# A change to a kernel

A Trainium2 kernel in raw Bass. Each change is traced through the code before it is run; then its result is given, and at the end why.

## The inputs

From the reference program:

~~~python
kernel_name = 'mk_decoder_postln_d2_seqx_r8_ca2f4a'
~~~

The reference program's inputs, by name, type and shape:

~~~text
x: float32 [4, 512, 128]
ctx_1024: float32 [4, 154, 128]
mask_Bx1xS2_if1: int32 [4, 1, 154]
mask_1x1xSxS2_ik0: int32 [1, 1, 512, 154]
L0_attn_qkv_w: float32 [384, 128]
L0_attn_qkv_b: float32 [384]
L0_attn_out_w: float32 [128, 128]
L0_attn_out_b: float32 [128]
L0_xattn_Wq: float32 [128, 128]
L0_xattn_bq: float32 [128]
L0_xattn_Wkv: float32 [128, 256]
L0_xattn_bkv: float32 [256]
L0_xattn_Wout: float32 [128, 128]
L0_xattn_bout: float32 [128]
L0_ffn_gamma_x: float32 [128]
L0_ffn_gamma_slot: float32 [128]
L0_ffn_slot_embeds: float32 [8, 64, 128]
L0_ffn_w1: float32 [128, 512]
L0_ffn_w2: float32 [512, 128]
L1_attn_Wq: float32 [128, 1024]
L1_attn_bq: float32 [1024]
L1_attn_Wk: float32 [128, 1024]
L1_attn_bk: float32 [1024]
L1_attn_Wv: float32 [128, 1024]
L1_attn_bv: float32 [1024]
L1_attn_Wproj: float32 [1024, 128]
L1_attn_bproj: float32 [128]
L1_attn_wq_feat: float32 [64, 32]
L1_attn_wk_feat: float32 [64, 32]
L1_xattn_Wq: float32 [128, 128]
L1_xattn_bq: float32 [128]
L1_xattn_Wk: float32 [128, 128]
L1_xattn_bk: float32 [128]
L1_xattn_Wv: float32 [128, 128]
L1_xattn_bv: float32 [128]
L1_xattn_Wo: float32 [128, 128]
L1_xattn_bo: float32 [128]
L1_ffn_in_proj_w: float32 [4, 384, 128]
L1_ffn_in_proj_b: float32 [4, 384]
L1_ffn_out_proj_w: float32 [4, 128, 128]
L1_ffn_out_proj_b: float32 [4, 128]
L1_ffn_ln1_w: float32 [4, 128]
L1_ffn_ln1_b: float32 [4, 128]
L1_ffn_lin1_w: float32 [4, 512, 128]
L1_ffn_lin1_b: float32 [4, 512]
L1_ffn_lin2_w: float32 [4, 128, 512]
L1_ffn_lin2_b: float32 [4, 128]
L1_ffn_ln2_w: float32 [4, 128]
L1_ffn_ln2_b: float32 [4, 128]
L1_ffn_gate_w: float32 [4, 128]
L1_ffn_gate_b: float32 [4]
~~~

## The kernel

This version passes the check below. Parts that the changes do not touch are left out, as marked.

~~~python
from contextlib import ExitStack
import concourse.bass as bass
from concourse import mybir
F32 = mybir.dt.float32
F16 = mybir.dt.float16
I32 = mybir.dt.int32
U32 = mybir.dt.uint32
ALU = mybir.AluOpType
ACT = mybir.ActivationFunctionType
AX = mybir.AxisListType
B, S, D = 4, 512, 128
H, DH = 16, 8
NG, GH = 4, 4
P = 128
# ... lines 15 to 23 stand in the diff
BIG = 60000.0
FH = 16
FD, FF = 64, 32
# ... lines 27 to 37 left out
class Attention:
    def __init__(self, name, kind, before, nk, wq, wk, wv, wo, bq, bk, bv, scale):
        self.name, self.kind, self.nk, self.before = name, kind, nk, before
        self.self_keys = kind in ("causal", "self")
        self.has_max = kind != "causal"
# ... lines 43 to 47 left out
        self.bq, self.bk, self.bv, self.scale, self.k_scale = bq, bk, bv, scale, 1.0
# ... lines 49 to 65 left out
    def place_select(self, i):
        if not self.has_max:
            return at(f"{self.name} select", 0.2 + 0.1 * i)
        return at(f"{self.name} select", 0.4 + 0.3 * i) if i < 2 else at(f"{self.name} max", 0.1 * i - 0.15)
# ... lines 70 to 79 left out
        for _, what, n in self.start():
# ... lines 81 to 83 left out
        for G in range(NG):
            for tile in range(self.tiles):
                steps = [("max", n) for n in self.steps_beside(G, tile)]
                out += steps[0:1] + [("select", i) for i in self.select_beside(G, tile)]
                out += [("score", G * self.tiles + tile)] + steps[1:]
                out += [("out", G - 1)] if self.follows("out", G, tile) else []
                out += [("turn", G + 1)] if self.has_max and self.follows("turn", G, tile) else []
        return out + [("out", NG - 1)]
    def bank_of(self, what, n):
        return self.order.index((what, n)) % 3
    def bank_before(self, what, n):
        p = self.order.index((what, n))
# ... lines 96 to 118 stand in the diff
        plan.extend([(f"norm x1 {s}", 7.4), (f"mlp {s}", 9), (f"norm y {s}", 9.6)])
    plan.extend([("norm 6", 6.2), ("store", 1)])
    starts = [sum(length for _, length in plan[:i]) for i in range(len(plan))]
# ... lines 122 to 124 left out
def at(phase, part=0.0):
    start, length = TIMELINE[phase]
    return start + length * part
# ... lines 128 to 138 left out
class Stream:
    def __init__(self, n, sb, psum, sem):
# ... lines 141 to 147 left out
        self.var = sb(name("var"), [P, 11, NT])
        self.rstd = sb(name("rstd"), [P, 11, NT])
# ... lines 150 to 156 stand in the diff
        self.o_sb = sb(name("o_sb"), [P, 2, S])
# ... lines 158 to 164 stand in the diff
        self.heads_T = sb(name("heads_T"), [P, S])
        self.xn = sb(name("xn"), [P, NT, D + 1])
        self.xn_T = sb(name("xn_T"), [P, S])
# ... lines 168 to 184 left out
        self.gw = sb(name("gw"), [P, 2])
        self.q_full, self.k_full = self.hid[:, 0, :], self.hid[:, 1, :]
# ... lines 187 to 194 stand in the diff
        self.den, self.dinv = self.o_sb[0:FH, 0, :], self.o_sb[0:FH, 1, :]
        self.slots, self.slots_T = self.heads, self.heads_T
# ... lines 197 to 202 left out
        self.p = psum(name("psum"), [P, 4, S])
        self.bank = [self.p[:, k, :] for k in range(4)]
        self.bank16 = [self.p[:, k, :].bitcast(F16) for k in range(4)]
        self.y = self.p[:, 3, :].rearrange("p (t d) -> p t d", t=NT)
# ... lines 207 to 218 stand in the diff
        self.normed = sig("normed")
        self.max_scored, self.reduced, self.m_parts_ready = sig("max_scored"), sig("reduced"), sig("m_parts_ready")
        self.m_turned, self.m_rows = sig("m_turned"), sig("m_rows")
        self.mix_normed, self.logits, self.logits_max = sig("mix_normed"), sig("logits"), sig("logits_max")
# ... lines 223 to 236 left out
def build(nc, t):
    with ExitStack() as ctx:
        def sb(name, shape, dt=F32):
            return ctx.enter_context(nc.sbuf_tensor(name, shape, dt))
# ... lines 241 to 243 left out
        def sem(name):
            sems.append(ctx.enter_context(nc.semaphore(name)))
# ... lines 246 to 257 stand in the diff
        half = sb("half", [P, NT])
        cols = sb("cols", [P, 6])
        cols_s = sb("cols_s", [P, 6])
        rows = sb("rows", [P, 9, D])
# ... lines 262 to 275 left out
        bias_q = sb("bias_q", [P, NT, SKP], F16)
        bias_kq = sb("bias_kq", [P, 2, S], F16)
        squares = sb("squares", [P, D])
        load_f, load_w, load_c, setup = sem("load_f"), sem("load_w"), sem("load_c"), sem("setup")
        composed, composed_out = sem("composed"), sem("composed_out")
        dve_step = sem("dve_step")
        streams = [Stream(n, sb, psum, sem) for n in range(2)]
# ... lines 283 to 290 stand in the diff
            .rearrange("p (t k) -> p t k", t=NT)
        mask_kq = s1.pt[:, 1, 2:4, :].bitcast(I32)
        def attentions(w):
            out = []
            head_scale = DH ** -0.5
            out.append(Attention("lin", "causal", [], S, w_a[:, 0, :], w_a[:, 1, :], w_a[:, 2, :], w_a[:, 3, :],
                                 cols_s[:, 0:1], cols_s[:, 1:2], rows[:, 0, :], LSCALE))
            out[-1].k_scale = LSCALE
            out.append(Attention("cross 0", "cross_key", out[:], SKP, w_a[:, 4, :], w_a[:, 5, :], w_a[:, 6, :], w_a[:, 7, :],
                                 cols_s[:, 2:3], cols[:, 3:4], rows[:, 2, :], head_scale))
            out.append(Attention("cross 1", "cross_full", out[:], SKP, w_a[:, 8, :], w_a[:, 9, :], w_a[:, 10, :],
                                 w_a[:, 11, :], cols_s[:, 4:5], cols[:, 5:6], rows[:, 4, :], head_scale))
            for s in range(TOPK):
                out.append(Attention(f"expert {s}", "self", out[:], S, w.ew[:, 0:D], w.ew[:, D:2 * D],
                                     w.ew[:, 2 * D:3 * D], w.ew[:, EO:EO + D], w.ebq[:, s:s + 1],
                                     w.ew[:, EIN - 1:EIN], w.er[:, 0, :], head_scale))
                out[-1].expert = s
            return out
        with nc.Block() as block:
            @block.sync
            def _(sp):
# ... lines 312 to 327 stand in the diff
                                 (slot_raw[:, :, :], t["slots"]),
                                 (gate_w[:, :], t["gate_w"]), (gate_b[:, :], t["gate_b"])):
                    sp.dma_start(dst, src).then_inc(load_w, 16)
                sp.wait_ge(setup, 1)
                sp.dma_start(mask_q[:, :, 0:SK], t["mask_q"]).then_inc(load_w, 16)
                sp.dma_start(mask_kq[:, 0, :], t["mask_kq"][0:P]).then_inc(load_w, 16)
                sp.dma_start(mask_kq[0:SK - P, 1, :], t["mask_kq"][P:SK]).then_inc(load_w, 16)
            @block.vector
            def _(dve):
                step = [0]
                def link(ins):
                    step[0] += 1
                    ins.then_inc(dve_step, 1)
                    dve.wait_ge(dve_step, step[0])
                nc.vector.memset(mask_kq[:, 1, :], 0)
                nc.vector.memset(mask_q[:, :, :], 0).then_inc(setup, 1)
                nc.vector.memset(ones[:, :], 1.0)
# ... lines 345 to 350 stand in the diff
                    nc.vector.memset(w.proc[:, :, D:D + 1], 1.0)
# ... lines 352 to 366 left out
                nc.vector.tensor_scalar(s0.var[:, 0, :], s0.var[:, 0, :], 1e-24, None, ALU.max).then_inc(s0.var_ready, 1)
                dve.wait_ge(s0.rstd_ready, 1)
# ... lines 369 to 379 left out
                nc.vector.tensor_copy(slot_T[:, :], s1.bank[1]).then_inc(composed_out, 1)
# ... lines 381 to 386 left out
            def _(pool):
                pool.wait_ge(s0.var_ready, 1)
                nc.gpsimd.tensor_tensor(s0.rstd[:, 0, :], s0.var[:, 0, :], half[:, :], ALU.pow).then_inc(s0.rstd_ready, 1)
            @block.tensor
            def _(pe):
# ... lines 392 to 394 left out
                for h in range(FH):
                    G, g = divmod(h, GH)
                    out = slice(h * FF, (h + 1) * FF)
                    mm(s0.bank[0][:, out], wq_t[:, h, :], feat[:, 0, :], start=True, stop=True)
                    mm(s0.bank[1][:, out], wk_t[:, h, :], feat[:, 1, :], start=True, stop=True)
                    mm(s0.bank[2][:, out], bias_rep[:, h, :], feat[:, 1, :], start=True, stop=True)
                    mm(s1.bank[0][FF * g:FF * (g + 1), G:G + 1], feat[:, 0, :], fbias[:, 0, h:h + 1], start=True, stop=True)
                    mm(s0.bank[3][FF * g:FF * (g + 1), G * D:(G + 1) * D], bias_rep_v[:, h, :], wp[:, h, :],
                       start=True, stop=True)
                pe.wait_ge(load_c, 16 * 14)
                pe.wait_ge(setup, 3)
                for j in range(NT):
                    last = nc.tensor.transpose(s1.bank[1][:, j * P:(j + 1) * P], s0.slots[:, j, :], eye[:, :])
                last.then_inc(composed, 1)
                pe.wait_ge(composed_out, 1)
                for h in range(FH):
                    last = mm(s0.bank[h // 4][:, (h % 4) * D:(h % 4 + 1) * D], wv_t[:, h, :], wp[:, h, :],
# ... lines 412 to 416 left out
        with nc.Fori(0, B // 2) as b:
            with nc.Block() as block:
# ... lines 419 to 421 left out
                def _(sp):
                    def stream(n, w):
                        one = lambda a: of_batch(a, n)
                        yield -LAG * n
                        sp.dma_start(w.x_T[:, :], one(t["x_T"])).then_inc(w.x_loaded, 16)
                        sp.dma_start(w.x[:, :, 0:D], one(t["x"]).rearrange("(t p) d -> p t d", p=P)).then_inc(w.x_loaded, 16)
                        sp.dma_start(w.mask_k[:, 0:SK], one(t["mask_k"])).then_inc(w.mask_loaded, 16)
                        sp.dma_start(w.c_T[:, 0:SK], one(t["ctx_T"])).then_inc(w.ctx_loaded, 16)
# ... lines 430 to 439 stand in the diff
                            if s == 0:
                                sp.wait_ge(w.g_top, 1)
                            else:
                                sp.wait_ge(w.projected, expert.past("projected") + 3)
                                sp.wait_ge(w.biased, expert.past("biased") + 2)
                            e = sp.value_load(w.idx8[0:1, s:s + 1], min_val=0, max_val=NE - 1)
                            sp.dma_start(w.ew[:, 0:EIN], t["ew"][bass.ds(e, 1)].squeeze(0)[:, 0:EIN]).then_inc(w.e_in, 16)
                            if s:
                                yield at("mlp 0", 1.0)
                                sp.wait_ge(w.e_y2, s)
                            sp.dma_start(w.ew[:, EIN:EWN], t["ew"][bass.ds(e, 1)].squeeze(0)[:, EIN:EWN])\
                                .then_inc(w.e_rest, 16)
                            if s:
                                yield at("norm y 0", 1.0)
                                sp.wait_ge(w.e_done, s)
# ... lines 455 to 457 left out
                        sp.wait_ge(w.x_done, 6)
# ... lines 459 to 461 left out
                    for w in streams:
                        sp.wait_ge(w.stored, 16)
                @block.gpsimd
                def _(pool):
                    def stream(w):
                        npow = [0]
                        def residual(bias, ready, count, src):
                            pool.wait_ge(ready, count)
                            nc.gpsimd.tensor_tensor(w.xb[:, :, :], src, bias.unsqueeze(1).to_broadcast([P, NT, D]),
                                                    ALU.add).then_inc(w.xb_done, 1)
                        def rsqrt():
                            k = npow[0]
                            pool.wait_ge(w.var_ready, k + 1)
# ... lines 475 to 480 stand in the diff
                        yield at("norm 1", 0.3)
# ... lines 482 to 487 stand in the diff
                        yield at("norm 3", 0.8)
                        residual(rows[:, 6, :], w.x_done, 3, x)
                        yield at("norm 4", 0.3)
# ... lines 491 to 496 stand in the diff
                            yield at(f"expert {s} select", 0.5)
# ... lines 498 to 511 left out
                def _(pe):
                    mm, tr = nc.tensor.matmul, nc.tensor.transpose
                    def turn(w, bank, src, name):
# ... lines 515 to 517 left out
                    def attention(w, a):
# ... lines 519 to 521 left out
                        mm(bank[1][:, 0:a.nk], a.wk, src[:, 0:a.nk], start=True, stop=True).then_inc(w.projected, 1)
# ... lines 523 to 531 left out
                        def take_bank(what, n):
                            k, before = a.bank_of(what, n), a.bank_before(what, n)
                            if before is not None:
                                pe.wait_ge(held_until[before[0]], a.past(counted[before[0]]) + before[1] + 1)
                            elif k < 2:
                                pe.wait_ge(w.biased, a.past("biased") + 2)
                            else:
                                pe.wait_ge(w.v_ready, a.past("v_ready") + 1)
                            return k
                        def select_rows(i):
                            G, keys = i // 2, i % 2 == 0
# ... lines 543 to 551 stand in the diff
                                pe.wait_ge(w.stacked, a.past("stacked") + 2 * G + 2)
# ... lines 553 to 574 stand in the diff
                            if tile == 0:
                                if a.has_max:
# ... lines 577 to 600 stand in the diff
                            done = G * a.tiles + min(GH * (kt + 1), a.tiles)
                            if a.has_max:
                                pe.wait_ge(w.weighted, a.past("weighted") + done)
                            else:
                                pe.wait_ge(w.diagonal, a.past("diagonal") + done)
                            if kt == 0 and G:
                                pe.wait_ge(w.o_out, a.past("o_out") + G)
                            if u == 0:
                                pe.wait_ge(w.v_ready, a.past("v_ready") + 1)
# ... lines 610 to 612 left out
                            for g in range(GH):
                                k0, k1 = (32 * g, 32 * g + 32) if rest else (0, P)
                                lo = kt * P if a.kind == "causal" else 0
# ... lines 616 to 620 left out
                        def turn_outputs(G):
                            k = take_bank("out", G)
                            pe.wait_ge(w.o_out, a.past("o_out") + G + 1)
# ... lines 624 to 656 left out
                                if a.has_max and a.follows("turn", G, tile):
# ... lines 658 to 663 left out
                        pe.wait_ge(w.normed, a.past("normed") + NG)
# ... lines 665 to 676 left out
                    def stream(w):
                        lin, cross0, cross1, *experts = attentions(w)
                        bank = w.bank
                        yield at("lin select")
                        pe.wait_ge(w.x_loaded, 32)
                        yield from attention(w, lin)
# ... lines 683 to 689 stand in the diff
                        pe.wait_ge(w.mix_normed, 1)
                        turn(w, bank[0], w.xn, "xn")
# ... lines 692 to 708 left out
                        for j in range(NT):
                            yield at("weights", j / (2 * NT))
                            pe.wait_ge(w.logits_max, NT + 2 + j)
                            mm(bank[j], scale_rows[:, :], w.nm_row[:, 0, :], start=False, stop=True,
                               skip_group_check=True).then_inc(w.rescored, 1)
# ... lines 714 to 717 left out
                        for j in range(NT):
# ... lines 719 to 726 left out
                            mm(bank[k], scale_rows[:, :], w.nm_row[:, 1, :], start=False, stop=True).then_inc(w.rescored, 1)
# ... lines 728 to 846 left out
                def _(act):
                    actv, copy = nc.scalar.activation, nc.scalar.copy
                    def take(w, dst, bank, name):
                        act.wait_ge(w.turned, turn_no(name))
                        copy(dst, bank).then_inc(w.turned_out, 1)
                    def attention(w, a):
                        yield at(f"{a.name} select")
                        act.wait_ge(w.projected, a.past("projected") + 1)
                        actv(w.k_full[:, 0:a.nk], w.bank[1][:, 0:a.nk], ACT.Identity, bias=a.bk,
                             scale=a.k_scale).then_inc(w.biased, 1)
                        act.wait_ge(w.projected, a.past("projected") + 2)
                        if a.expert is not None:
                            act.wait_ge(w.e_bias, a.expert + 1)
                        actv(w.q_full, w.bank[0], ACT.Identity, bias=a.bq, scale=a.scale).then_inc(w.biased, 1)
# ... lines 861 to 881 stand in the diff
                            if a.kind == "causal":
                                lo = tile // GH * P
                                copy(w.pt[:, u % 2, g, lo:S], bank[:, lo:S]).then_inc(w.weighted, 1)
                            else:
                                actv(w.pt[:, u % 2, g, :], bank, ACT.Exp).then_inc(w.weighted, 1)
                        def outputs(G):
                            act.wait_ge(w.pv_done, a.past("pv_done") + (G + 1) * a.units)
                            if G >= 2:
                                act.wait_ge(w.o_turned, a.past("o_turned") + G - 1)
                            copy(w.o_sb[:, G % 2, :], w.bank[3]).then_inc(w.o_out, 1)
# ... lines 892 to 908 left out
                    def stream(w):
# ... lines 910 to 916 left out
                        def rows_out(which):
                            act.wait_ge(w.rows_turned, which + 1)
                            copy(w.nm_row[:, which, :], w.bank16[0][0:2, 0:S]).then_inc(w.rows_out, 1)
# ... lines 920 to 972 left out
                def _(dve):
                    V = nc.vector
                    step = [0]
                    def link(ins):
                        step[0] += 1
                        ins.then_inc(dve_step, 1)
                        dve.wait_ge(dve_step, step[0])
                    def attention(w, a):
                        for i, (full, hi, lo, n) in enumerate(((w.k_full, w.k_hi, w.k_lo, a.nk),
                                                               (w.q_full, w.q_hi, w.q_lo, S))):
                            yield at(f"{a.name} select", 0.1 + 0.05 * i)
                            dve.wait_ge(w.biased, a.past("biased") + i + 1)
# ... lines 985 to 987 left out
                            V.tensor_tensor(lo[:, 0:n], full[:, 0:n], hi[:, 0:n], ALU.subtract).then_inc(w.split, 1)
                        yield at(f"{a.name} select", 0.2)
                        dve.wait_ge(w.projected, a.past("projected") + 3)
                        if a.expert is not None:
                            dve.wait_ge(w.e_rest, 32 * (a.expert + 1))
                        V.tensor_tensor(w.v[:, 0:a.units, 0:H * (DH + 1)].rearrange("p k (h c) -> p k h c", h=H)[:, :, :, 0:DH],
                                        w.bank[2][:, 0:a.units * D].rearrange("p (k h d) -> p k h d", k=a.units, h=H),
                                        a.bv.rearrange("p (h d) -> p h d", h=H).unsqueeze(1)
                                        .to_broadcast([P, a.units, H, DH]), ALU.add).then_inc(w.v_ready, 1)
                        if a.expert == 0:
                            yield at("expert 0 select", 0.25)
                            dve.wait_ge(w.g_exp, 1)
                            link(V.reciprocal(w.gsum[0:1, 1:2], w.gsum[0:1, 0:1]))
                            V.tensor_scalar(w.gw1[:, :], w.gexp[0:1, 4:6], w.gsum[0:1, 1:2], None, ALU.mult)\
                                .then_inc(w.g_weights, 1)
# ... lines 1003 to 1016 stand in the diff
                            if a.self_keys:
                                qt, g = i // GH, i % GH
# ... lines 1019 to 1026 stand in the diff
                            dve.wait_ge(w.reduced, a.past("reduced") + (G + 1) * a.msteps)
                            link(V.tensor_scalar(w.m_full[:, :, :], w.neg_max[:, G, :, :], MCAP, 1.0 / MSCALE,
# ... lines 1029 to 1040 stand in the diff
                            dve.wait_ge(w.weighted, a.past("weighted") + G * a.tiles + tile + 1)
                            block_ = w.pt[:, u % 2, g, kt * P:(kt + 1) * P]
                            V.tensor_tensor(block_, block_, causal[:, :], ALU.mult).then_inc(w.diagonal, 1)
                        def normalise(G):
                            dve.wait_ge(w.o_turned, a.past("o_turned") + G + 1)
                            if G >= 2:
                                dve.wait_ge(w.normed, a.past("normed") + G - 1)
# ... lines 1048 to 1050 left out
                                link(V.tensor_scalar(rden, o[:, :, :, DH], 1e-6 * LSCALE ** 2 if a.kind == "causal" else 1e-30,
                                                     None, ALU.max))
# ... lines 1053 to 1056 left out
                            V.tensor_tensor(w.heads[:, :, c:c + GH * DH].rearrange("p t (g d) -> p t g d", g=GH),
                                            o[:, :, :, 0:DH], rden.unsqueeze(3).to_broadcast([P, NT, GH, DH]),
                                            ALU.mult).then_inc(w.normed, 1)
# ... lines 1060 to 1069 left out
                                if tile and a.has_max and a.follows("turn", G, tile - 1):
# ... lines 1071 to 1102 left out
                    def stream(w):
                        lin, cross0, cross1, *experts = attentions(w)
                        npow, nxb = [0], [0]
                        def add_residual(ready, count, phase):
# ... lines 1107 to 1110 left out
                            link(V.tensor_tensor(w.r[:, :, :], w.y, w.xb[:, :, :], ALU.add))
                        def new_x(phase):
                            last = yield from layernorm(w, npow, phase, w.x)
# ... lines 1114 to 1121 stand in the diff
                        yield from attention(w, cross0)
                        yield from add_residual(w.y_ready, 2, "norm 2")
# ... lines 1124 to 1134 left out
                        for which in range(2):
# ... lines 1136 to 1144 left out
                            V.tensor_tensor(w.nm_parts[:, which, :, 1], w.nm_full[:, which, :], w.nm_parts[:, which, :, 0],
                                            ALU.subtract).then_inc(w.logits_max, 1)
# ... lines 1147 to 1208 left out
                        for s in range(TOPK):
# ... lines 1210 to 1219 left out
                            V.tensor_tensor(w.x1, w.norm, wide(3), ALU.add).then_inc(w.e_x1, 1)
# ... lines 1221 to 1226 left out
                            ins = V.scalar_tensor_tensor(out=out, in0=w.norm, scalar=w.gw[:, s:s + 1], in1=prev,
# ... lines 1228 to 1233 left out
                    by_plan(stream(s0), stream(s1))
            nc.all_engine_barrier()
            nc.gpsimd.sem_clear(range(sems[0].num, sems[-1].num + 1))
# ... lines 1237 to 1270 stand in the diff
    i = {k: np.asarray(a) for k, a in i.items()}
    cut = lambda w: w.reshape(-1, P, w.shape[1]).transpose(1, 0, 2)
    per_head = lambda w: w.reshape(FH, FD, D).transpose(1, 0, 2)
# ... lines 1274 to 1315 left out
~~~

## The check

Each version is built for the chip and then run in the instruction-level simulator with its race detector on. The run must end, and the outputs must be finite and agree with the reference within bounds. A version can fail by a data race, a semaphore race, a deadlock, NaN or inf, wrong values, a read of memory that it has not written, or a refusal by the build. The simulator fills memory that was never written with NaN and refuses most reads of bytes that still belong to an earlier tile. The race detector takes semaphore waits and drains, with what follows from them, as order. Queue order serves between TensorE's matmuls and transposes, except in the row-tile case below; on another engine it does not order a compute instruction's write after an earlier compute instruction's read, whatever the distance. It also counts as data races, when nothing orders them, two engines on one PSUM bank and 32-partition quadrant, reads included; two matmuls from different row tiles of one tiling mode into one bank and quadrant; and two Pool instructions in which different Q7 cores both read or both write the same 16 partitions, the cores being counted from each operand's start partition. A wait on an engine's compute instruction covers its earlier compute instructions. Most reads of SBUF or PSUM bytes last written under another tensor's name are refused, padding included.

## Change 1, to the kernel above

~~~diff
--- before.py
+++ after.py
@@ -15,9 +15,10 @@
 NT = S // P
 SK = 154
 SKP = P + 32
-ST = 3 * GH * DH
-MR = ST + 2 * GH
-MK = MR + 1
+HR = 32
+ST = 3 * DH
+MR = ST + 1
+MK = MR + 2
 LSCALE = 1024.0
 MSCALE = 256.0
 MCAP = 1.6e7
@@ -96,23 +97,19 @@
         return self.order[p - 3] if p >= 3 else None
     def past(self, what):
         return sum(a.counts[what] for a in self.before)
-    def rows(self, with_max):
-        if self.kind == "cross_key":
-            return MK
-        return MR if self.has_max and with_max else ST
 def timeline():
     plan = []
     def attention(name, select, first, group):
         plan.extend([(f"{name} select", select), (f"{name} max", first)])
         plan.extend([(f"{name} group {G}", group) for G in range(NG)])
         plan.append((f"{name} tail", 5))
-    attention("lin", 9, 1, 16)
+    attention("lin", 7, 1, 16)
     plan.append(("norm 1", 6.2))
-    attention("cross 0", 6, 12, 12)
+    attention("cross 0", 5, 10, 10)
     plan.extend([("norm 2", 6.2), ("unit norm", 4.25), ("logits", 16.1), ("weights", 14), ("slots", 6),
                  ("hidden", 6.9), ("processed", 4), ("combine", 5), ("norm 3", 6.2), ("queries", 6), ("keys", 8),
                  ("sums", 4.65), ("scale", 8), ("spread", 6), ("features", 5), ("norm 4", 6.2)])
-    attention("cross 1", 6, 12, 12)
+    attention("cross 1", 5, 10, 10)
     plan.extend([("norm 5", 6.2), ("gate", 6)])
     for s in range(TOPK):
         attention(f"expert {s}", 6, 24.2, 24)
@@ -150,7 +147,8 @@
         self.c_T = sb(name("c_T"), [P, SKP + 96])
         self.mask_k = sb(name("mask_k"), [1, SKP], I32)
         self.bias_k = sb(name("bias_k"), [1, SKP], F16)
-        self.k_st = sb(name("k_st"), [P, NG, GH, S], F16)
+        self.k_st = sb(name("k_st"), [P, NG, S], F16)
+        self.k_rest = sb(name("k_rest"), [P, NG, GH, HR], F16)
         self.q_st = sb(name("q_st"), [P, NG, S], F16)
         self.v = sb(name("v"), [P, NT, H * (DH + 1) + 32 - DH - 1])
         self.pt = sb(name("pt"), [P, 2, GH, S])
@@ -158,7 +156,8 @@
         self.hid = sb(name("hid"), [P, NT, S])
         self.neg_max = sb(name("neg_max"), [P, NG, NT, GH])
         self.m_full = sb(name("m_full"), [P, NT, GH])
-        self.m_parts = sb(name("m_parts"), [P, NT, 2, GH], F16)
+        self.m_parts = sb(name("m_parts"), [P, NT, P], F16)
+        self.m_part = self.m_parts[:, :, :].rearrange("p t (g r) -> p t g r", g=GH)
         self.rden = sb(name("rden"), [P, 2, NT, GH])
         self.heads_1 = sb(name("heads"), [P, NT, D + 1])
         self.heads = self.heads_1[:, :, 0:D]
@@ -187,8 +186,6 @@
         self.q_hi, self.q_lo = [self.hid[:, 2, :].bitcast(F16)[:, i * S:(i + 1) * S] for i in range(2)]
         self.k_hi, self.k_lo = [self.hid[:, 3, :].bitcast(F16)[:, i * S:(i + 1) * S] for i in range(2)]
         self.kp = self.hid
-        self.k_dense = self.pt[:, 1, 0:2, :].rearrange("p a b -> p (a b)").bitcast(F16)\
-            .rearrange("p (g k) -> p g k", g=NG)
         self.disp, self.comb = self.pt[:, 0, :, :], self.pt[:, 1, :, :]
         self.qp, self.qn = self.disp, self.comb
         self.kpre = self.o_sb
@@ -207,12 +204,12 @@
         self.four = self.p[:, 0:2, 0:2 * (D + 1)].rearrange("p a (b d) -> p a b d", b=2)
         sig = lambda what: sem(name(what))
         self.x_loaded, self.ctx_loaded, self.stored = sig("x_loaded"), sig("ctx_loaded"), sig("stored")
-        self.mask_loaded, self.bias_ready, self.bias_placed = sig("mask_loaded"), sig("bias_ready"), sig("bias_placed")
+        self.mask_loaded, self.bias_ready, self.k_spread = sig("mask_loaded"), sig("bias_ready"), sig("k_spread")
         self.x_done, self.xb_done = sig("x_done"), sig("xb_done")
         self.var_ready, self.rstd_ready = sig("var_ready"), sig("rstd_ready")
         self.turned, self.turned_out = sig("turned"), sig("turned_out")
         self.projected, self.biased, self.split = sig("projected"), sig("biased"), sig("split")
-        self.selected, self.stacked, self.k_masked = sig("selected"), sig("stacked"), sig("k_masked")
+        self.selected, self.stacked = sig("selected"), sig("stacked")
         self.v_ready, self.y_ready = sig("v_ready"), sig("y_ready")
         self.scored, self.weighted, self.diagonal = sig("scored"), sig("weighted"), sig("diagonal")
         self.pv_done, self.o_out, self.o_turned = sig("pv_done"), sig("o_out"), sig("o_turned")
@@ -246,12 +243,15 @@
             return sems[-1]
         eye = sb("eye", [P, P])
         causal = sb("causal", [P, P])
-        colmask = sb("colmask", [P, GH])
+        quadmask = sb("quadmask", [P, GH])
+        k_col, q_col = sb("k_col", [P, 1]), sb("q_col", [P, 1])
         headmask = sb("headmask", [P, NG, FH])
         eye16 = sb("eye16", [P, P], F16)
         bigeye = sb("bigeye", [P, P], F16)
-        select = sb("select", [P, 2, NG, ST], F16)
-        select_q = sb("select_q", [P, 2, NG, ST], F16)
+        bigrep = sb("bigrep", [HR, P], F16)
+        mask_row = sb("mask_row", [1, P], F16)
+        select = sb("select", [P, 2, NG, P], F16)
+        select_q = sb("select_q", [P, 2, NG, P], F16)
         scale_rows = sb("scale_rows", [2, P], F16)
         headrep = sb("headrep", [FH, NG, P])
         ones = sb("ones", [1, P])
@@ -283,8 +283,7 @@
         s0, s1 = streams
         wq_t, wk_t, wv_t = [a[0:FD].rearrange("p t (a d) -> p (t a) d", d=D)
                             for a in (s0.pt[:, 0, :, :], s0.pt[:, 1, :, :], s0.hid[:, :, :])]
-        wp, bias_rep = [s0.k_st[0:FD, i:i + 2, :, :].rearrange("p a b k -> p (a b k)").bitcast(F32)
-                        .rearrange("p (h d) -> p h d", h=FH) for i in (0, 2)]
+        wp, bias_rep = sb("wp", [FD, FH, D]), sb("bias_rep", [FD, FH, D])
         bias_rep_v = s1.hid[0:FD, 0, :].rearrange("p (h f) -> p h f", h=FH)
         slot_raw = s1.pt[:, 0, 0, :].rearrange("p (t d) -> p t d", t=NT)
         mask_q = s1.pt[:, 1, 0:2, :].rearrange("p a b -> p (a b)").bitcast(I32)[:, 0:NT * SKP]\
@@ -312,16 +311,17 @@
                 for dst, src in ((feat[:, :, :], t["feat"]), (fbias[:, :, :], t["fbias"]), (wq_t[:, :, :], t["wq_t"]),
                                  (wk_t[:, :, :], t["wk_t"]), (wp[:, :, :], t["wp"]), (wv_t[:, :, :], t["wv_t"])):
                     sp.dma_start(dst, src).then_inc(load_f, 16)
+                c32, c16 = 2 * P + GH + NG * FH, 3 * P
                 for dst, src in ((eye[:, :], t["c32"][:, 0:P]),
-                                 (causal[:, :], t["c32"][:, P:2 * P]), (colmask[:, :], t["c32"][:, 2 * P:2 * P + GH]),
-                                 (headmask[:, :, :], t["c32"][:, 2 * P + GH:2 * P + GH + NG * FH]),
+                                 (causal[:, :], t["c32"][:, P:2 * P]), (quadmask[:, :], t["c32"][:, 2 * P:2 * P + GH]),
+                                 (headmask[:, :, :], t["c32"][:, 2 * P + GH:c32]),
+                                 (k_col[:, :], t["c32"][:, c32:c32 + 1]), (q_col[:, :], t["c32"][:, c32 + 1:c32 + 2]),
                                  (headrep[:, :, :], t["headrep"]),
                                  (eye16[:, :], t["c16"][:, 0:P]), (bigeye[:, :], t["c16"][:, P:2 * P]),
-                                 (select[:, :, :, :], t["c16"][:, 2 * P:2 * P + 2 * NG * ST]),
-                                 (select_q[:, :, :, :], t["c16"][:, 2 * P + 2 * NG * ST:]),
-                                 (s0.k_st[ST:MR, :, :, :], t["krows"]), (s1.k_st[ST:MR, :, :, :], t["krows"]),
-                                 (s0.q_st[MR:MK, :, :], t["bigrow"]), (s1.q_st[MR:MK, :, :], t["bigrow"]),
-                                 (scale_rows[:, :], t["scale_rows"])):
+                                 (bigrep[:, :], t["c16"][0:HR, 2 * P:c16]),
+                                 (select[:, :, :, :], t["c16"][:, c16:c16 + 2 * NG * P]),
+                                 (select_q[:, :, :, :], t["c16"][:, c16 + 2 * NG * P:]),
+                                 (mask_row[:, :], t["mask_row"]), (scale_rows[:, :], t["scale_rows"])):
                     sp.dma_start(dst, src).then_inc(load_c, 16)
                 for dst, src in ((cols[:, :], t["cols"]), (rows[:, :, :], t["rows"].partition_broadcast(P)),
                                  (w_a[:, :, :], t["w_a"]), (w1[:, :], t["w1"]), (w2[:, :, :], t["w2"]),
@@ -345,6 +345,7 @@
                 nc.vector.memset(half[:, :], -0.5)
                 for w in streams:
                     nc.vector.memset(w.c_T[:, :], 0.0)
+                    nc.vector.memset(w.m_parts[:, :, :], 0.0)
                     nc.vector.memset(w.mask_k[:, :], 0)
                     nc.vector.memset(w.x[:, :, D:D + 1], 1.0)
                     nc.vector.memset(w.xn[:, :, D:D + 1], 1.0)
@@ -430,10 +431,6 @@
                         for i in range(1, 4):
                             sp.dma_start(w.c_T[:, P + 32 * i:P + 32 * i + SK - P], one(t["ctx_T"])[:, P:SK])\
                                 .then_inc(w.ctx_loaded, 16)
-                        yield at("lin select", 0.1)
-                        sp.wait_ge(w.bias_ready, 1)
-                        sp.dma_start(w.k_st[MR:MK, :, :, 0:SKP].rearrange("p a b k -> p (a b) k"),
-                                     w.bias_k[:, :].unsqueeze(1).to_broadcast([1, H, SKP])).then_inc(w.bias_placed, 16)
                         expert = attentions(w)[3]
                         for s in range(TOPK):
                             yield at("gate", 0.5) if s == 0 else at("expert 0 select", 1.0)
@@ -475,6 +472,13 @@
                             nc.gpsimd.tensor_tensor(w.rstd[:, k, :], w.var[:, k, :], half[:, :], ALU.pow)\
                                 .then_inc(w.rstd_ready, 1)
                             npow[0] += 1
+                        def spread_rest(a):
+                            pool.wait_ge(w.stacked, a.past("stacked") + 2 * NG)
+                            nc.gpsimd.tensor_tensor(w.k_rest[:, :, :, :],
+                                                    w.k_st[:, :, P:SKP].unsqueeze(2).to_broadcast([P, NG, GH, HR]),
+                                                    quadmask[:, :].unsqueeze(1).unsqueeze(3).to_broadcast([P, NG, GH, HR]),
+                                                    ALU.mult).then_inc(w.k_spread, 1)
+                        _, cross0, cross1, *_ = attentions(w)
                         x = w.x[:, :, 0:D]
                         yield at("lin select")
                         residual(rows[:, 1, :], w.x_loaded, 32, x)
@@ -482,6 +486,8 @@
                         rsqrt()
                         yield at("norm 1", 0.8)
                         residual(rows[:, 3, :], w.x_done, 1, x)
+                        yield at("cross 0 max", 0.9)
+                        spread_rest(cross0)
                         for phase in ("norm 2", "unit norm", "norm 3"):
                             yield at(phase, 0.3)
                             rsqrt()
@@ -491,6 +497,8 @@
                         rsqrt()
                         yield at("norm 4", 0.8)
                         residual(rows[:, 5, :], w.x_done, 4, x)
+                        yield at("cross 1 max", 0.9)
+                        spread_rest(cross1)
                         yield at("norm 5", 0.3)
                         rsqrt()
                         for s in range(TOPK):
@@ -543,9 +551,12 @@
                             if i < 2:
                                 pe.wait_ge(w.split, a.past("split") + i + 1)
                             n, hi, lo, sel = (a.nk, w.k_hi, w.k_lo, select) if keys else (S, w.q_hi, w.q_lo, select_q)
-                            out = bank[take_bank("select", i)][0:ST, 0:n]
+                            out, masked = bank[take_bank("select", i)][:, 0:n], keys and a.kind == "cross_key"
                             mm(out, sel[:, 0, G, :], hi[:, 0:n], start=True, stop=False)
-                            mm(out, sel[:, 1, G, :], lo[:, 0:n], start=False, stop=True).then_inc(w.selected, 1)
+                            last = mm(out, sel[:, 1, G, :], lo[:, 0:n], start=False, stop=not masked)
+                            if masked:
+                                last = mm(out, mask_row[:, :], w.bias_k[:, :], start=False, stop=True)
+                            last.then_inc(w.selected, 1)
                         def max_step(n):
                             G, i = divmod(n, a.msteps)
                             if i == 0:
@@ -553,22 +564,25 @@
                             out = bank[take_bank("max", n)]
                             if a.self_keys:
                                 qt, g = i // GH, i % GH
-                                mm(out[:, 0:a.nk], w.q_st[0:ST, G, qt * P:(qt + 1) * P], w.k_st[0:ST, G, g, 0:a.nk],
+                                r = slice(HR * g, HR * g + MR)
+                                mm(out[:, 0:a.nk], w.q_st[r, G, qt * P:(qt + 1) * P], w.k_st[r, G, 0:a.nk],
                                    start=True, stop=True).then_inc(w.max_scored, 1)
                                 return
-                            qt, g = i // 2, 2 * (i % 2)
-                            out, K = out[:, 0:2 * SKP].rearrange("p (j k) -> p j k", j=2), a.rows(False)
-                            last = mm(out, w.q_st[0:K, G, qt * P:(qt + 1) * P], w.k_st[0:K, G, g:g + 2, 0:SKP],
-                                      start=True, stop=a.kind == "cross_key")
+                            q2, g = i // GH, i % GH
+                            r = slice(HR * g, HR * g + MR)
+                            for j in range(2):
+                                qt = 2 * q2 + j
+                                last = mm(out[:, j * SKP:(j + 1) * SKP], w.q_st[r, G, qt * P:(qt + 1) * P], w.k_st[r, G, 0:SKP],
+                                          start=j == 0, stop=True, skip_group_check=True)
                             if a.kind == "cross_full":
-                                last = mm(out, bigeye[:, :], bias_q[:, qt, :].unsqueeze(1).to_broadcast([P, 2, SKP]),
-                                          start=False, stop=True)
+                                last = mm(out[:, 0:2 * SKP].rearrange("p (j k) -> p j k", j=2), bigeye[:, :],
+                                          bias_q[:, 2 * q2:2 * q2 + 2, :], start=False, stop=True, skip_group_check=True)
                             last.then_inc(w.max_scored, 1)
                         def turn_max(G):
                             k = take_bank("turn", G)
                             pe.wait_ge(w.m_parts_ready, a.past("m_parts") + G + 1)
                             for qt in range(NT):
-                                last = tr(w.bank16[k][ST:MR, qt * P:(qt + 1) * P], w.m_parts[:, qt, :, :], eye16[:, :])
+                                last = tr(w.bank16[k][:, qt * P:(qt + 1) * P], w.m_parts[:, qt, :], eye16[:, :])
                             last.then_inc(w.m_turned, 1)
                         def score(G, tile):
                             k = take_bank("score", G * a.tiles + tile)
@@ -577,24 +591,20 @@
                                     pe.wait_ge(w.m_rows, a.past("m_rows") + G + 1)
                                 else:
                                     pe.wait_ge(w.stacked, 2 * G + 2)
-                                    pe.wait_ge(w.k_masked, G + 1)
-                            K = a.rows(True)
                             if a.self_keys or tile < GH:
                                 kt, g = divmod(tile, GH)
                                 lo = kt * P if a.kind == "causal" else 0
-                                out = bank[k]
-                                last = mm(out[:, lo:S], w.k_st[0:K, G, g, kt * P:(kt + 1) * P], w.q_st[0:K, G, lo:S],
+                                out, r = bank[k], slice(HR * g, HR * g + (MK if a.has_max else ST))
+                                last = mm(out[:, lo:S], w.k_st[r, G, kt * P:(kt + 1) * P], w.q_st[r, G, lo:S],
                                           start=True, stop=a.kind != "cross_full")
                                 if a.kind == "cross_full":
                                     last = mm(out, bigeye[:, :], bias_kq[:, 0, :], start=False, stop=True)
                             else:
-                                for g in range(GH):
-                                    out = w.p[32 * g:32 * g + 32, k, :]
-                                    last = mm(out, w.k_st[0:K, G, g, P:SKP], w.q_st[0:K, G, :], start=True,
-                                              stop=a.kind != "cross_full")
-                                    if a.kind == "cross_full":
-                                        last = mm(out, bigeye[0:32, 0:32], bias_kq[0:32, 1, :], start=False, stop=True,
-                                                  tile_position=(0, 32 * g))
+                                if G == 0:
+                                    pe.wait_ge(w.k_spread, 1 if a.kind == "cross_key" else 2)
+                                last = mm(bank[k], w.k_rest[:, G, :, :], w.q_st[:, G, :], start=True, stop=a.kind != "cross_full")
+                                if a.kind == "cross_full":
+                                    last = mm(bank[k], bigrep[:, :], bias_kq[0:HR, 1, :], start=False, stop=True)
                             last.then_inc(w.scored, 1)
                         def weigh(u):
                             G, kt = divmod(u, a.units)
@@ -683,7 +693,7 @@
                         yield from turn_x(w, 1)
                         yield at("cross 0 select")
                         pe.wait_ge(w.ctx_loaded, 16 * 4)
-                        pe.wait_ge(w.bias_placed, 16)
+                        pe.wait_ge(w.bias_ready, 1)
                         pe.wait_ge(w.turned_out, turn_no("x 1"))
                         yield from attention(w, cross0)
                         yield at("unit norm", 0.8)
@@ -861,21 +871,16 @@
                         def stack_rows(i):
                             G, keys = i // 2, i % 2 == 0
                             act.wait_ge(w.selected, a.past("selected") + i + 1)
-                            if keys and a.kind == "causal":
-                                copy(w.k_dense[0:ST, G, :], w.bank[a.bank_of("select", i)][0:ST, :]).then_inc(w.stacked, 1)
-                                return
-                            if not keys:
-                                copy(w.q_st[0:ST, G, :], w.bank[a.bank_of("select", i)][0:ST, :]).then_inc(w.stacked, 1)
-                                return
-                            for g in range(GH):
-                                last = actv(w.k_st[0:ST, G, g, 0:a.nk], w.bank[a.bank_of("select", i)][0:ST, 0:a.nk], ACT.Identity,
-                                            scale=colmask[0:ST, g:g + 1])
-                            last.then_inc(w.stacked, 1)
+                            bank = w.bank[a.bank_of("select", i)]
+                            if keys:
+                                actv(w.k_st[:, G, 0:a.nk], bank[:, 0:a.nk], ACT.Identity, bias=k_col[:, 0:1]).then_inc(w.stacked, 1)
+                            elif a.kind == "cross_key":
+                                actv(w.q_st[:, G, :], bank, ACT.Identity, bias=q_col[:, 0:1]).then_inc(w.stacked, 1)
+                            else:
+                                copy(w.q_st[:, G, :], bank).then_inc(w.stacked, 1)
                         def weights(G, tile):
                             u, g = G * a.units + tile // GH, tile % GH
                             act.wait_ge(w.scored, a.past("scored") + G * a.tiles + tile + 1)
-                            if a.kind == "causal" and u == 1 and g == 0:
-                                act.wait_ge(w.k_masked, NG)
                             if u >= 2 and g == 0:
                                 act.wait_ge(w.pv_done, a.past("pv_done") + u - 1)
                             bank = w.bank[a.bank_of("score", G * a.tiles + tile)]
@@ -1003,14 +1008,6 @@
                             yield at("expert 0 select", 0.5)
                             dve.wait_ge(w.g_spread, 1)
                             V.tensor_copy(w.gw[:, :], w.bank[3][:, 8:10]).then_inc(w.g_ready, 1)
-                        if a.kind == "causal":
-                            for G in range(NG):
-                                yield a.place_select(2 * G)
-                                dve.wait_ge(w.stacked, 2 * G + 1)
-                                for g in range(GH):
-                                    last = V.tensor_scalar(w.k_st[0:ST, G, g, 0:a.nk], w.k_dense[0:ST, G, 0:a.nk],
-                                                           colmask[0:ST, g:g + 1], None, ALU.mult)
-                                last.then_inc(w.k_masked, 1)
                         def reduce(n):
                             G, i = divmod(n, a.msteps)
                             dve.wait_ge(w.max_scored, a.past("max_scored") + n + 1)
@@ -1019,8 +1016,8 @@
                                 V.tensor_reduce(w.neg_max[:, G, qt, g:g + 1], w.bank[a.bank_of("max", n)][:, 0:a.nk], AX.X, ALU.max,
                                                 negate=True).then_inc(w.reduced, 1)
                             else:
-                                qt, g = i // 2, 2 * (i % 2)
-                                V.tensor_reduce(w.neg_max[:, G, qt, g:g + 2],
+                                q2, g = i // GH, i % GH
+                                V.tensor_reduce(w.neg_max[:, G, 2 * q2:2 * q2 + 2, g],
                                                 w.bank[a.bank_of("max", n)][:, 0:2 * SKP].rearrange("p (j k) -> p j k", j=2), AX.X,
                                                 ALU.max, negate=True).then_inc(w.reduced, 1)
                         def parts(G):
@@ -1029,12 +1026,12 @@
                                                  ALU.min, ALU.mult))
                             if G:
                                 dve.wait_ge(w.m_turned, a.past("m_turned") + G)
-                            link(V.tensor_copy(w.m_parts[:, :, 0, :], w.m_full[:, :, :]))
-                            V.tensor_tensor(w.m_parts[:, :, 1, :], w.m_full[:, :, :], w.m_parts[:, :, 0, :], ALU.subtract)\
+                            link(V.tensor_copy(w.m_part[:, :, :, MR], w.m_full[:, :, :]))
+                            V.tensor_tensor(w.m_part[:, :, :, MR + 1], w.m_full[:, :, :], w.m_part[:, :, :, MR], ALU.subtract)\
                                 .then_inc(w.m_parts_ready, 1)
                         def m_rows(G):
                             dve.wait_ge(w.m_turned, a.past("m_turned") + G + 1)
-                            V.tensor_copy(w.q_st[ST:MR, G, :], w.bank16[a.bank_of("turn", G)][ST:MR, 0:S])\
+                            V.tensor_tensor(w.q_st[:, G, :], w.bank16[a.bank_of("turn", G)][:, 0:S], w.q_st[:, G, :], ALU.add)\
                                 .then_inc(w.m_rows, 1)
                         def diagonal(G, tile):
                             u, (kt, g) = G * a.units + tile // GH, divmod(tile, GH)
@@ -1114,8 +1111,7 @@
                             last.then_inc(w.x_done, 1)
                         yield at("lin select")
                         dve.wait_ge(w.mask_loaded, 16)
-                        V.tensor_scalar(w.bias_k[:, :], w.mask_k[:, :], 0, -BIG, ALU.is_equal, ALU.mult)
-                        V.memset(w.q_st[ST:MR, :, :], 0.0).then_inc(w.bias_ready, 1)
+                        V.tensor_scalar(w.bias_k[:, :], w.mask_k[:, :], 0, -BIG, ALU.is_equal, ALU.mult).then_inc(w.bias_ready, 1)
                         yield from attention(w, lin)
                         yield from add_residual(w.y_ready, 1, "norm 1")
                         yield from new_x("norm 1")
@@ -1237,34 +1233,35 @@
             nc.all_engine_barrier()
 def constants():
     import numpy as np
-    c32 = np.zeros((P, 2 * P + GH + NG * FH), np.float32)
+    c32 = np.zeros((P, 2 * P + GH + NG * FH + 2), np.float32)
     p = np.arange(P)
     c32[:, 0:P] = np.eye(P)
     c32[:, P:2 * P] = p[:, None] <= p[None, :]
     for g in range(GH):
-        c32[:, 2 * P + g] = (p % 32) // DH == g
+        c32[:, 2 * P + g] = p // HR == g
     for G in range(NG):
         for g in range(GH):
             c32[32 * g:32 * g + 32, 2 * P + GH + G * FH + GH * G + g] = 1
+    c32[:, -2] = MSCALE * ((p % HR >= MR) & (p % HR < MK))
+    c32[:, -1] = BIG * (p % HR == ST)
     headrep = np.zeros((FH, NG, P), np.float32)
     for h in range(FH):
         headrep[h, h // GH, (h % GH) * FF:(h % GH + 1) * FF] = 1
-    sel = np.zeros((2, P, 2, NG, ST), np.float16)
-    for G in range(NG):
+    sel = np.zeros((2, P, 2, NG, P), np.float16)
+    for h in range(H):
+        G, g = divmod(h, GH)
         for part in range(3):
-            for c in range(32):
-                sel[0, 32 * G + c, int(part == 1), G, 32 * part + c] = 1
-                sel[1, 32 * G + c, int(part == 2), G, 32 * part + c] = 1
-    c16 = np.concatenate([np.eye(P), BIG * np.eye(P), sel[0].reshape(P, -1), sel[1].reshape(P, -1)], 1).astype(np.float16)
-    krow = np.zeros((2, GH, NG, GH), np.float16)
-    for g in range(GH):
-        krow[:, g, :, g] = MSCALE
-    krow = krow.reshape(2 * GH, NG, GH, 1)
+            for c in range(DH):
+                row = HR * g + DH * part + c
+                sel[0, DH * h + c, int(part == 1), G, row] = 1
+                sel[1, DH * h + c, int(part == 2), G, row] = 1
+    bigrep = np.zeros((P, P))
+    bigrep[0:HR] = BIG * np.tile(np.eye(HR), GH)
+    c16 = np.concatenate([np.eye(P), BIG * np.eye(P), bigrep, sel[0].reshape(P, -1), sel[1].reshape(P, -1)], 1)
     return {
-        "c32": c32, "c16": c16, "headrep": headrep,
-        "krows": np.ascontiguousarray(np.broadcast_to(krow, (2 * GH, NG, GH, S))),
+        "c32": c32, "c16": c16.astype(np.float16), "headrep": headrep,
+        "mask_row": (p[None, :] % HR == ST).astype(np.float16),
         "scale_rows": np.full((2, P), MSCALE, np.float16),
-        "bigrow": np.full((1, NG, S), BIG, np.float16),
     }
 def layout(i):
     import numpy as np
~~~

### Trace

1. Hunks in order.
 - Constants: HR=32, ST=24, MR=25, MK=27.
 - `rows` goes; some plan lengths shrink.
 - Stream: `k_st` becomes [P,4,512] F16, `k_rest` [P,4,4,32] is new, `m_parts` becomes [P,4,128] with view `m_part`; `k_dense` goes.
 - Semaphores: `bias_placed` and `k_masked` go, `k_spread` comes.
 - Build: `quadmask`, `k_col`, `q_col`, `bigrep`, `mask_row` come, `select` widens, `wp`/`bias_rep` get their own tensors.
 - SP: constant loads change, the bias placement DMA goes.
 - DVE setup: memset of `m_parts`.
 - Pool: `spread_rest` for both cross attentions.
 - PE: select, max, turn, score. ACT: `stack_rows`, one wait dropped. DVE: masking dropped, reduce, parts and `m_rows` changed, `bias_ready` moved. Host constants follow.

2. Space. Per stream `k_st` goes 16384 to 4096 bytes, `k_rest` adds 1024, `m_parts` goes 64 to 1024: net -10304, twice -20608. Added: `wp` and `bias_rep` 2*8192, the selects 2*512, `bigrep` 256, `mask_row` 256, two columns 8: 17928. The sum falls by 2680 bytes, so this version asks for less than the passing one.

3. Does `pe.wait_ge(load_c, 16 * 14)` still match? New list: eye, causal, quadmask, headmask, k_col, q_col, headrep, eye16, bigeye, bigrep, select, select_q, mask_row, scale_rows, which is 14. Offsets: c32=256+4+64=324; host width is 326, and `c32[:, -2]`, `c32[:, -1]` are columns 324 and 325. c16: three 128-blocks, then 1024 for each select. `bigrep` takes rows 0:32 of block three, which are filled. `mask_row` is (1,128). All agree.

4. Selection arithmetic. For head h, G=h//4, g=h%4; rows 32g+8*part+c read input row 8h+c. Keys use lo for part 1, queries lo for part 2: khi*qhi + klo*qhi + khi*qlo. Rows 24..31 of each quadrant come out zero, and all 128 PSUM partitions are written by `out = bank[...][:, 0:n]`. For cross_key keys, `mm(out, mask_row, bias_k, start=False, stop=True)` adds the bias at row 24; `bias_k` has 160 columns and a.nk is SKP=160. `k_col` adds 256 at rows 25 and 26; `q_col` adds 60000 at query row 24. 60000 fits F16. The product is -3.6e9 for masked keys. For the other kinds row 24 is zero on both sides.

5. Who orders `bias_k`? DVE writes it with `.then_inc(w.bias_ready, 1)`; PE has `pe.wait_ge(w.bias_ready, 1)` before cross 0, the only reader. The next loop trip rewrites it after the barrier and semaphore clear. The padding columns of `mask_k` are memset, so nothing unwritten is read.

6. Max steps for self: row slices 0:25, 32:57, 64:89, 96:121, one bank each. Different row tiles meeting in one bank would be a race. Holders three apart in the order share a bank, and `take_bank` waits on the consumer's count of the holder three back, whose read followed the earlier matmul's completion. Adjacent holders use different banks. Closed by `pe.wait_ge(held_until[before[0]], ...)`.

7. Max for cross: i=0..7, q2=i//4, g=i%4. i=0: qt 0 and 1, head 0, columns 0:160 and 160:320; i=7: qt 2 and 3, head 3. Does start only at j=0 give right sums? The Trainium skill's PSUM page says the first matmul clears the bits of the whole bank over the quadrants written, here all four; so j=1 finds clear bits and overwrites. Both use row tile g. For cross_full, `bigeye` with `bias_q[:, 2*q2:2*q2+2, :]` then accumulates on 320 set columns; it has K=128, a different tiling mode from the 32-row one. DVE reduces [P,2,160] into `neg_max[:, G, 2*q2:2*q2+2, g]`, shape [P,2]. Eight steps per G, as before (4*2), so a hidden msteps of 8 serves both.

8. Turned maxima. `parts` writes columns 32g+25 and 32g+26 of each `m_parts[:, qt, :]`; the rest stays zero from the setup memset. Four F16 transposes of 128 columns fill aligned pairs in one bank. `m_rows` adds the whole 128-row result to `q_st[:, G, :]`: one PSUM input, one SBUF input, F16 output in SBUF, legal. Rows 25 and 26 were zero, others receive zero. Could it overwrite `q_st` while PE still reads it in max? DVE waits `m_turned`, whose transposes follow the max matmuls on the TensorE queue, and the skill says matmuls complete in program order. ACT's write of `q_st` is ordered through `stacked`. Overwriting `m_parts` waits `m_turned` G; at a new attention DVE already waited for the fourth turn in `m_rows(3)`.

9. Score, ordinary tiles: K=27 with maxima, 24 for causal, operands on the same partitions. 256*(hi+lo) restores the negated maximum, with MCAP/256=62500 inside F16. For causal, G=0 waits `stacked` 2 and G=3 waits 8, covering key then query stack; the key is now written unmasked in one ACT instruction, so the missing `k_masked` guards nothing. The dropped ACT wait protected `k_dense` inside `pt`, which no longer exists.

10. Rest tile (tile 4 of cross). `k_rest[:, G, :, :]` holds in column 32g+c only the rows of quadrant g, by `quadmask` p//32==g. K=128 against `q_st[:, G, :]` gives row 32g+c for head g, the layout `weigh` slices as 32*g. Rows 27..31 of both are zero. For cross_full `bigrep` (32x128) repeats the bias rows over the four quadrants; its mode differs from the K=128 matmul's.

11. Pool's `spread_rest`: all operands are SBUF, [P,4,4,32], three free dims with zero steps for broadcasts; start partition 0, so each core stays on its own partitions. It waits stacked+8. Can it deadlock? PE waits `k_spread` at G=0 tile 4. `place_select` puts selects 2..7 at 0.05 to 0.55 of "max", ahead of Pool's 0.9 and of group 0. The body of `start` and `select_beside` is left out; the printed placement says all eight precede group 0. Counts: cross 0 makes 1, cross 1 makes 2, matching `1 if a.kind == "cross_key" else 2`.

12. Overwrites around it. ACT's cross 1 write of `k_st` follows `selected`, which PE raises after waiting `k_spread`, so Pool's read is finished. Pool's second write of `k_rest` follows cross 1 `stacked`, hence PE's cross 0 scores. Between loop trips the barrier stands.

13. Leftover names: `colmask`, `a.rows`, `k_dense`, `bias_placed` and `k_masked` have no printed use left; omitted lines are not judged. `wp` and `bias_rep` keep shape [64,16,128]; `wp` is loaded by DMA, `bias_rep`'s writer is in omitted lines.

14. Weighing: no fault followed from the printed lines. The riskiest new access is Pool's read of `k_st` into `k_rest`; `pool.wait_ge(w.stacked, ... + 2 * NG)` and `pe.wait_ge(w.k_spread, ...)` close its two sides. The remaining doubt is the unseen select order, where a late select would hang. The forecast is a pass.

Verdict before the run: it passes the check (chance of passing: 79 in 100).

### Result

The version was refused by the build.

~~~text
ValueError: Your last dimension for in_c32 ap.ap=[[326, 128]] isn't contiguous! This results in O(n) DMAs for 1 element each. Fix or silence with `dma_start(..., allow_slow_non_contiguous=True)` or `with nc.allow_non_contiguous_dma(reason=...)`, which add [1, 1] padding
  line 1310, in kernel: build(nc, aps)
  line 309, in build: @block.sync
  line 325, in _: sp.dma_start(dst, src).then_inc(load_c, 16)
~~~

## Trying a fix

The message refuses a DMA access pattern on in_c32, [[326, 128]]: 128 elements, 326 apart. The host array is 256 + 4 + 64 + 2 = 326 columns wide, so a one-column slice takes one element from each row and no contiguous last dimension remains. The change's line with `c32:c32 + 1` and `c32 + 1:c32 + 2` makes two such loads, for `k_col` and `q_col`; the first stops the build and the second has the same slip. A repair needs at least two adjacent columns per load. One merged load would make 13 completions against `pe.wait_ge(load_c, 16 * 14)`. Loading columns 324 and 325 into both tiles keeps 14; only the `q_col` use must then name its second column. The other c32 slices are wider.

~~~diff
--- before.py
+++ after.py
@@ -245,5 +245,5 @@
         causal = sb("causal", [P, P])
         quadmask = sb("quadmask", [P, GH])
-        k_col, q_col = sb("k_col", [P, 1]), sb("q_col", [P, 1])
+        k_col, q_col = sb("k_col", [P, 2]), sb("q_col", [P, 2])
         headmask = sb("headmask", [P, NG, FH])
         eye16 = sb("eye16", [P, P], F16)
@@ -316,5 +316,5 @@
                                  (causal[:, :], t["c32"][:, P:2 * P]), (quadmask[:, :], t["c32"][:, 2 * P:2 * P + GH]),
                                  (headmask[:, :, :], t["c32"][:, 2 * P + GH:c32]),
-                                 (k_col[:, :], t["c32"][:, c32:c32 + 1]), (q_col[:, :], t["c32"][:, c32 + 1:c32 + 2]),
+                                 (k_col[:, :], t["c32"][:, c32:c32 + 2]), (q_col[:, :], t["c32"][:, c32:c32 + 2]),
                                  (headrep[:, :, :], t["headrep"]),
                                  (eye16[:, :], t["c16"][:, 0:P]), (bigeye[:, :], t["c16"][:, P:2 * P]),
@@ -876,5 +876,5 @@
                                 actv(w.k_st[:, G, 0:a.nk], bank[:, 0:a.nk], ACT.Identity, bias=k_col[:, 0:1]).then_inc(w.stacked, 1)
                             elif a.kind == "cross_key":
-                                actv(w.q_st[:, G, :], bank, ACT.Identity, bias=q_col[:, 0:1]).then_inc(w.stacked, 1)
+                                actv(w.q_st[:, G, :], bank, ACT.Identity, bias=q_col[:, 1:2]).then_inc(w.stacked, 1)
                             else:
                                 copy(w.q_st[:, G, :], bank).then_inc(w.stacked, 1)
~~~

Both loads now end in a contiguous run of two floats, as the four-column `quadmask` load ends in four. The count on `load_c` stays 14 and the two tiles need 8 more bytes per partition, well within the 2680 saved. Key bias stays column 0; query bias becomes column 1. The refusal came early in the build, so the row-tiled matmuls, the Pool spread and the select order remain untested; a second fault there is the main risk. Chance of passing: 72 in 100.

The patched version passed the check.

The run confirms that two-column loads are accepted and that 14 completions still satisfy the wait; the patched version was not run on a chip. The patch cures the refusal and adds no order. The try's "at least two adjacent columns per load" is too strict: the message itself offers `allow_slow_non_contiguous=True` and `nc.allow_non_contiguous_dma`, which keep the one-column loads. Nor does the patch lower the number of runs that the message complains of: each load still reads 128 separate short runs, now of two floats instead of one. It gives up a little space and traffic: each tile carries a column that it does not use, and both loads move the same data. A single shared two-column tile, with every wait for all the `load_c` loads lowered to 13, would be another repair.

## Why change 1 failed

The deciding rule is the builder's, which its message applies here: in a raw Bass kernel, the last dimension of a DMA access pattern must not have a step greater than 1 unless the call or a context manager allows it. In DRAM, a dimension of length 1 does not count as that last dimension. The DMA page of the Trainium skill states the related cost: a strided last dimension lowers to one descriptor per element. Before the change the narrowest load from `c32` was `colmask`, with four adjacent columns.

On a chip. The build refuses this version, so no program exists and nothing reaches a chip.

The trace in hindsight. Step 3 is where the fault was missed, though its counts and offsets hold. It visited the two loads, checked that columns 324 and 325 exist and that there are 14 loads, and ended "All agree." It never asked whether a one-column slice of a row-major DRAM tensor is a legal DMA source. That the last dimension of size 1 would be acceptable was assumed.

The widths that the step itself wrote down were enough to raise the question, and the neighbouring `quadmask` load showed the accepted form.

Step 14 is false where it says that no fault followed from the printed lines and forecasts a pass: the two refused loads are printed in the diff. It named Pool's `spread_rest` as the riskiest access, although these DMA operands were new too.

To carry over. When a change adds or reshapes a DMA, write down its access pattern in DRAM without size-1 dimensions; if the remaining last step is greater than 1, as when one column is sliced out of a wider tensor, this builder refuses it in a raw Bass kernel unless the call or a context manager explicitly allows it.
